# A change to a kernel

A Trainium2 kernel in raw Bass for eight cores. Each change is traced through the code before it is run; then its result is given, and at the end why.

## The inputs

From the reference program:

~~~python
kernel_name = 'mk_prb_d1_jaxref_1024_598236'
def setup_inputs(seed: int = 0):
    np.random.seed(seed)
    _w = jnp.asarray
    def _L0_attn_setup():
        import jax, jax.numpy as jnp
        import numpy as np
        D = 1024
        key = jax.random.key(seed)
        ks = jax.random.split(key, 7)
        s = D ** (-0.5)
        return {'x': jax.random.normal(ks[0], (8, 2048, D), dtype=jnp.float32), 'Wq': jax.random.normal(ks[1], (D, D), dtype=jnp.float32) * s, 'bq': jax.random.normal(ks[2], (D,), dtype=jnp.float32) * 0.01, 'Wk': jax.random.normal(ks[3], (D, D), dtype=jnp.float32) * s, 'bk': jax.random.normal(ks[4], (D,), dtype=jnp.float32) * 0.01, 'Wv': jax.random.normal(ks[5], (D, D), dtype=jnp.float32) * s, 'bv': jax.random.normal(ks[6], (D,), dtype=jnp.float32) * 0.01}
    _L0_attn_in = _L0_attn_setup()
    def _L0_ffn_setup():
        import jax, jax.numpy as jnp
        import numpy as np
        B, S, H, E = (2, 8192, 1024, 8)
        SCALE = 0.5
        key = jax.random.key(seed)
        k1, k2 = jax.random.split(key)
        x = jax.random.normal(k1, (B, S, H), dtype=jnp.float32)
        gate_w = jax.random.normal(k2, (E, H), dtype=jnp.float32) * 0.02
        coeff = SCALE * (1.0 + 0.05 * jnp.arange(E, dtype=jnp.float32))
        expert_w = coeff[:, None, None] * jnp.eye(H, dtype=jnp.float32)
        return {'x': x, 'gate_w': gate_w, 'expert_w': expert_w}
    _L0_ffn_in = _L0_ffn_setup()
    _d = {
        "L0_attn_x": _L0_attn_in["x"],
        "L0_attn_Wq": _L0_attn_in["Wq"],
        "L0_attn_bq": _L0_attn_in["bq"],
        "L0_attn_Wk": _L0_attn_in["Wk"],
        "L0_attn_bk": _L0_attn_in["bk"],
        "L0_attn_Wv": _L0_attn_in["Wv"],
        "L0_attn_bv": _L0_attn_in["bv"],
        "L0_ffn_gate_w": _L0_ffn_in["gate_w"],
        "L0_ffn_expert_w": _L0_ffn_in["expert_w"],
    }
    _x0 = _d["L0_attn_x"]
    _d["L0_attn_x"] = jax.random.normal(jax.random.fold_in(jax.random.key(seed), 1), (8, 4096, 1024), dtype=_x0.dtype)
    del _x0
    return _d
~~~

## The kernel

This version passes the check below. Parts that the changes do not touch are left out, as marked.

~~~python
import contextlib
import numpy as np
import ml_dtypes
import concourse.bass as bass
import concourse.mybir as mybir
from concourse.bass_utils import run_bass_kernel_spmd
F32 = mybir.dt.float32
BF16 = mybir.dt.bfloat16
U32 = mybir.dt.uint32
U8 = mybir.dt.uint8
Act = mybir.ActivationFunctionType
Alu = mybir.AluOpType
AX = mybir.AxisListType.X
S = 4096
D = 1024
E = 8
NT = S // 128
NB = S // 256
NP = 16 * NB
LEAD = 20
NX = 39
C0 = 104
R0 = 90
ROUTE_AT = {R0 + s: k for k, s in enumerate((0, 2, 3, 4, 5, 6, 7, 9))}
PRE = 8
G0 = -16
def half(n):
    return 2 * C0 + 1 + 8 * n
def units_before(c):
    if c <= 0:
        return PRE + max(0, c - G0) * 5 // 8
    return min(4 * NT, units_before(0) + c * 5 // 4)
def early(i):
    return i % 2 == 0 and 12 <= i
T_AT = {half(n): n for n in range(NX)}
H0_AT = {half(n) + 2: n for n in range(NX)}
H1_AT = {half(n) + 4: n for n in range(NX)}
BASE_AT = {c + 1: u // 4 for c in range(G0, NP)
           for u in range(units_before(c), units_before(c + 1)) if u % 4 == 3}
BASE_AT[-LEAD] = 1
LAST = max(NP, half(NX - 1) // 2 + 6)
GROUPS = [(i,) for i in range(4)] + [(i, i + 1) for i in range(4, NT, 2)]
STAT_AFTER = {2: 4, 3: 5, 4: 6, 5: 7}
STAT_AFTER.update({i: i // 2 + 5 for i in range(6, NT - 6, 2)})
def sub_step(b, k):
    return 16 * b + (-3, -2, -1)[k] if k < 3 else 16 * b + 2 * k - 5
SUB_AT = {sub_step(b, k): 8 * b + k for b in range(NB) for k in range(8)}
def build_nc():
    nc = bass.Bass("TRN2", target_bir_lowering=False, dynamic_dma_scratch_size=4096)
    def ext(name, shape, dt=F32):
        return nc.dram_tensor(name, shape, dt, kind="ExternalInput").ap()
# ... lines 52 to 56 left out
    gw_h = ext("gwb", [128, E * D])
# ... lines 58 to 66 left out
    out_h = nc.dram_tensor("out", [S + 128, D], F32, kind="ExternalOutput").ap()
    s_Q = nc.dram_tensor("s_Q", [NB, 128, 2048], BF16, kind="Internal").ap()
    s_xnb = nc.dram_tensor("s_xnb", [S + 128, D], BF16, kind="Internal").ap()
    s_W = nc.dram_tensor("s_W", [E * 256, 4096], BF16, kind="Internal").ap()
    base = 4224
    RB = base + 131072
    def at(name, shape, dt, off):
        return nc.alloc_sbuf_tensor_at(name, shape, dt, offset=off)
    V = at("V", [128, NT * D], BF16, base)
    xnT = at("xnT", [128, NT * D], BF16, base + 65536)
# ... lines 77 to 81 left out
    ZB = RB + 61440
# ... lines 83 to 88 left out
    xnb = at("xnb", [128, 4 * D], BF16, RB + 73728)
# ... lines 90 to 92 left out
    px1 = at("px1", [128, 3 * D], F32, RB + 49152)
    G1 = at("G1", [128, 3 * D], F32, ZB)
    G2 = at("G2", [128, 4 * D], F32, ZB + 12288)
    px = at("px", [128, 2 * D], F32, ZB)
    xn2 = at("xn2", [128, 2 * D], BF16, ZB + 8192)
    rc = at("rc_s", [128, 288], F32, ZB)
    tri = at("tri_s", [128, 256], BF16, ZB + 1152)
    mxr = at("mxr", [128, 32], F32, ZB + 1664)
# ... lines 101 to 117 left out
    xg = at("xg", [128, D], BF16, ZB + 16384)
    xgT = at("xgT", [128, D], BF16, ZB + 18432)
    ye = at("ye", [128, 2 * D], F32, ZB + 20480)
    SB = ZB + 28672
    ident = at("ident", [128, 128], F32, SB)
    identb = at("identb", [128, 128], BF16, SB + 512)
    logit = at("logit", [128, 256], F32, SB + 768)
    mv = at("mv", [128, 64], F32, SB + 1792)
    cq = at("cq", [128, 32], F32, SB + 1792)
    nmean = at("nmean", [128, 32], F32, SB + 2048)
    rstd = at("rstd", [128, 32], F32, SB + 2176)
    nmr = at("nmr", [128, 32], F32, SB + 2304)
# ... lines 130 to 133 left out
    vb = at("vb", [128, 9], F32, SB + 2592)
# ... lines 135 to 139 left out
    linv = at("linv", [128, 2], F32, SB + 2816)
# ... lines 141 to 144 left out
    V3 = V[:].rearrange("p (t f) -> p t f", t=NT)
# ... lines 146 to 148 left out
    EPS, ZERO, ONE = cst[:, 0:1], cst[:, 1:2], cst[:, 2:3]
# ... lines 150 to 152 left out
    def slot(j):
        o = 512 * (j % LEAD)
        return ring[:, o:o + 512]
    def ptile(c, t, q):
        o = 1024 * (c % LEAD) + 256 * t + 128 * q
        return ringP[:, o:o + 128]
    with contextlib.ExitStack() as es:
        def sem(name):
            return es.enter_context(nc.semaphore(name))
        pO = [es.enter_context(nc.psum_tensor(f"pO{q}", [128, D], F32)) for q in range(2)]
        pS = es.enter_context(nc.psum_tensor("pS", [128, D], F32))
        pM = es.enter_context(nc.psum_tensor("pM", [128, 512], F32))
        pE = es.enter_context(nc.psum_tensor("pE", [128, 512], F32))
        pMb = pM[:].bitcast(BF16)
        pEb = pE[:].bitcast(BF16)
# ... lines 168 to 177 left out
        a_rstd = sem("a_rstd")
        p_nmr = sem("p_nmr")
        a_xnb = sem("a_xnb")
        a_xn2 = sem("a_xn2")
        st_xnb = [sem(f"st_xnb{p}") for p in range(2)]
        t_tp = sem("t_tp")
        a_xnT = sem("a_xnT")
        t_V = sem("t_V")
        v_V = sem("v_V")
        t_u = sem("t_u")
# ... lines 188 to 191 left out
        t_M = sem("t_M")
        a_M = sem("a_M")
        t_vb = sem("t_vb")
        v_vb = sem("v_vb")
        t_Q = sem("t_Q")
        a_Q = sem("a_Q")
        st_Q = [sem(f"st_Q{p}") for p in range(2)]
# ... lines 199 to 201 left out
        ld_g2 = sem("ld_g2")
        ld_g7 = sem("ld_g7")
        v_g2 = sem("v_g2")
        ld_rx = [sem(f"ld_rx{p}") for p in range(2)]
        v_rd = sem("v_rd")
        p_rs1 = sem("p_rs1")
        a_base = sem("a_base")
        st_base = [sem(f"st_base{p}") for p in range(2)]
        ld_Qb = [sem(f"ld_Qb{p}") for p in range(2)]
        t_S = sem("t_S")
        a_S = sem("a_S")
# ... lines 213 to 217 left out
        v_sub = sem("v_sub")
        a_P = sem("a_P")
        t_PV = sem("t_PV")
        p_add = sem("p_add")
        p_sum = sem("p_sum")
        p_fold = sem("p_fold")
        t_l = sem("t_l")
        v_l = sem("v_l")
        a_O = sem("a_O")
        st_out = sem("st_out")
# ... lines 228 to 238 left out
        t_H = sem("t_H")
        a_y = sem("a_y")
        st_y = [sem(f"st_y{p}") for p in range(2)]
        blk = es.enter_context(nc.Block("main"))
        @blk.sync
        def _(sy):
            def load_x(i):
                p = i % 6
                sy.dma_start(xin[:, p * D:(p + 1) * D],
                             x_h[i * 128:(i + 1) * 128, :]).then_inc(ld_x[p], 16)
            def g_row(e):
                return gw_h[:, e * D:(e + 1) * D]
            load_x(0)
# ... lines 252 to 262 left out
            def x_used(i):
                sy.wait_ge(a_xnb, i + 1)
                if early(i):
                    sy.wait_ge(v_x, (i - 12) // 2 + 1)
            for i in range(NT - 6):
                x_used(i)
                load_x(i + 6)
                if i == 3:
                    sy.dma_start(gx[:], g_row(1)).then_inc(ld_gx, 16)
                    sy.dma_start(g0x[:], g_row(0)).then_inc(ld_gx, 16)
            def load_px(i):
                p = (i + 2) % 3
                if i >= 3:
                    sy.wait_ge(v_pd, i - 2)
                sy.dma_start(px1[:, p * D:(p + 1) * D],
                             x_h[i * 128:(i + 1) * 128, :]).then_inc(ld_px[p], 16)
            for i in (26, 27, 28, 29):
                x_used(i)
            load_px(0)
            for k, e in ((2, 0), (0, 2), (1, 3)):
                sy.dma_start(G1[:, k * D:(k + 1) * D], g_row(e)).then_inc(ld_g1, 16)
            x_used(30)
            load_px(1)
            x_used(31)
            for i in range(2, NT):
                load_px(i)
                if i == 5:
                    sy.wait_ge(t_tp, NT)
                    sy.wait_ge(v_V, NT)
                    for k in range(3):
                        sy.dma_start(G2[:, k * D:(k + 1) * D],
                                     g_row(4 + k)).then_inc(ld_g2, 16)
            sy.dma_start(s_xnb[S:S + 128, :], zb_h).then_inc(ld_z, 16)
            sy.dma_start(out_h[S:S + 128, :], zf_h).then_inc(ld_z, 16)
            def load_rx(i):
                p = i % 2
                if i >= 2:
                    sy.wait_ge(st_base[p], 16 * (i // 2))
                sy.dma_start(px[:, p * D:(p + 1) * D],
                             x_h[i * 128:(i + 1) * 128, :]).then_inc(ld_rx[p], 16)
            sy.wait_ge(v_pd, NT)
            sy.dma_start(G2[:, 3 * D:4 * D], g_row(7)).then_inc(ld_g7, 16)
            load_rx(0)
            load_rx(1)
            for i in range(NT):
                p = i % 2
                sy.wait_ge(a_base, i + 1)
                sy.dma_start(out_h[i * 128:(i + 1) * 128, :],
                             px[:, p * D:(p + 1) * D]).then_inc(st_base[p], 16)
                sy.dma_start(s_xnb[i * 128:(i + 1) * 128, :],
                             xn2[:, p * D:(p + 1) * D]).then_inc(st_xnb[p], 16)
                if i + 2 < NT:
                    load_rx(i + 2)
            for p in range(2):
                sy.wait_ge(st_base[p], 16 * 16)
                sy.wait_ge(st_xnb[p], 16 * 16)
            sy.dma_start(rc[:], rc_h).then_inc(ld_rc, 16)
            sy.dma_start(tri[:], tri_h).then_inc(ld_rc, 16)
            sy.wait_ge(ld_z, 32)
        @blk.gpsimd
        def _(g):
            def load_wqk(n):
                wt, wh = (Wq, wq_h) if n < 8 else (Wk, wk_h)
                k = n % 8
                g.dma_start(wt[:, k * D:(k + 1) * D],
                            wh[k * 128:(k + 1) * 128, :]).then_inc(ld_wqk, 16)
            g.wait_ge(ld_x[0], 16)
            for k in range(8):
                g.dma_start(Wv[:, k * D:(k + 1) * D],
                            wv_h[k * 128:(k + 1) * 128, :]).then_inc(ld_wv[k], 16)
            for k, ts in enumerate(GROUPS):
                g.wait_ge(a_rstd, k + 1)
                cs = slice(ts[0], ts[-1] + 1)
                g.tensor_tensor(nmr[:, cs], nmean[:, cs], rstd[:, cs],
                                op=Alu.mult).then_inc(p_nmr, 1)
                if k >= 5:
                    load_wqk(k - 5)
# ... lines 340 to 343 left out
            g.tensor_scalar(rs1[:], rstd[:], 1.0, 1.0, op0=Alu.mult,
                            op1=Alu.add).then_inc(p_rs1, 1)
            def cast_w(n):
                r = slice(64 * n, 64 * n + 64)
                g.dma_start(s_W[r, :].rearrange("r (k f) -> (r k) f", f=D),
                            ew_h[r, :].rearrange("r (k f) -> (r k) f", f=D)
                            ).then_inc(cw, 16)
            adds = 0
            def psum(G):
# ... lines 353 to 360 left out
                else:
                    g.wait_ge(p_sum, G)
                    g.tensor_tensor(acc[:], acc[:], P0, op=Alu.add).then_inc(p_add, 1)
                    adds += 1
                    g.wait_ge(p_add, adds)
                    g.tensor_tensor(acc[:], acc[:], P1, op=Alu.add).then_inc(p_sum, 1)
                if G % 8 == 7:
                    g.wait_ge(p_sum, G + 1)
                    g.tensor_tensor(acc[:, 0:256], acc[:, 0:256], acc[:, 256:512],
                                    op=Alu.add).then_inc(p_fold, 1)
            added = 0
            scattered = 0
            def all_scattered():
                if scattered >= 1:
                    g.wait_ge(st_y[0], 16 * ((scattered + 1) // 2))
                if scattered >= 2:
                    g.wait_ge(st_y[1], 16 * (scattered // 2))
            def add_out(b, q):
                i = 2 * b + q
                g.wait_ge(a_O, i + 1)
                g.dma_start(out_h[i * 128:(i + 1) * 128, :], stag[:, q * D:(q + 1) * D],
                            accum_op=Alu.add).then_inc(st_out, 16)
            def gather_w(n, h):
                if n >= 1:
                    g.wait_ge(t_H, 2 * (n - 1) + h + 1)
                g.indirect_dma_start(
                    We[:, h * 4096:(h + 1) * 4096], None,
                    s_W, bass.IndirectOffsetOnAxis(widx[:, 2 * n + h:2 * n + h + 1], 0)
                ).then_inc(ld_w[h], 16)
            def gather_x(n):
                if n >= 1:
                    g.wait_ge(t_xT, n)
                g.indirect_dma_start(
                    xg[:], None, s_xnb, bass.IndirectOffsetOnAxis(perm[:, n:n + 1], 0)
                ).then_inc(ld_xg, 16)
            def scatter_y(n):
                g.wait_ge(a_y, 2 * n + 2)
                g.wait_ge(st_out, 16 * added)
                all_scattered()
                g.indirect_dma_start(
                    out_h, bass.IndirectOffsetOnAxis(perm[:, n:n + 1], 0),
                    ye[:, (n % 2) * D:(n % 2 + 1) * D], None,
                    compute_op=Alu.add).then_inc(st_y[n % 2], 16)
            for c in range(-LEAD, LAST + 1):
                G = (c + 3) // 2
                if c % 2 == 1 and 0 <= G < 8 * NB and G % 8 > 1:
                    psum(G)
# ... lines 408 to 413 left out
                    cast_w(n)
                if c == R0 + 10:
                    g.wait_ge(v_perm, 1)
                    for p in range(2):
                        g.wait_ge(st_xnb[p], 16 * 16)
                    g.wait_ge(ld_z, 32)
                    gather_x(0)
                    g.wait_ge(v_perm, 2)
                    g.wait_ge(cw, 16 * 32)
                    gather_w(0, 0)
                    gather_w(0, 1)
                    for p in range(2):
                        g.wait_ge(st_base[p], 16 * 16)
                for h in (2 * c - 1, 2 * c):
                    if h in T_AT and T_AT[h] + 1 < NX:
                        gather_x(T_AT[h] + 1)
                    if h in H0_AT and H0_AT[h] + 1 < NX:
                        gather_w(H0_AT[h] + 1, 0)
                    if h in H1_AT and H1_AT[h] + 1 < NX:
                        gather_w(H1_AT[h] + 1, 1)
                for h in (2 * c - 2, 2 * c - 1):
                    if h in H1_AT:
                        scatter_y(H1_AT[h])
                        scattered += 1
                if c % 16 == 0 and 16 <= c <= NP:
                    b = c // 16 - 1
                    for p in range(2):
                        g.wait_ge(st_base[p], 16 * (b + 1))
                    all_scattered()
                    add_out(b, 0)
                    add_out(b, 1)
                    added += 2
            g.wait_ge(st_out, 32 * NB)
            g.wait_ge(st_y[0], 16 * 20)
            g.wait_ge(st_y[1], 16 * 19)
        @blk.vector
        def _(v):
# ... lines 451 to 453 left out
            v.memset(logit[:], 0.0)
            def stat(k):
                ts = GROUPS[k]
                for i in ts:
                    p = i % 6
                    v.wait_ge(ld_x[p], 16 * (i // 6 + 1))
                    if i >= 4:
                        v.drain()
                    for h in range(2):
                        o = (i % 4) * 12 + 6 * h
                        v.bn_stats(st6[:, o:o + 6],
                                   xin[:, p * D + h * 512:p * D + (h + 1) * 512])
                v.drain()
                for i in ts:
                    o = (i % 4) * 12
                    v.bn_aggr(mv[:, 2 * i:2 * i + 2], st6[:, o:o + 12])
                v.drain()
                a, b = ts[0], ts[-1] + 1
                mvk = mv[:, 2 * a:2 * b].rearrange("p (i m) -> p i m", m=2)
                v.tensor_scalar(nmean[:, a:b], mvk[:, :, 0], -1.0, None,
                                op0=Alu.mult).then_inc(v_stat, 1)
            def unit(xt, row, i, out):
                v.drain()
                v.scalar_tensor_tensor(dump[:], xt, nmean[:, i:i + 1], row,
                                       op0=Alu.add, op1=Alu.mult, accum_out=out)
            def pass1(i):
                p = (i + 2) % 3
                v.wait_ge(ld_px[p], 16 * (i // 3 + 1))
                xt = px1[:, p * D:(p + 1) * D]
                if not early(i):
                    unit(xt, gx[:], i, logit[:, 8 * i + 1:8 * i + 2])
                unit(xt, G1[:, 0:D], i, logit[:, 8 * i + 2:8 * i + 3])
                unit(xt, G1[:, D:2 * D], i, logit[:, 8 * i + 3:8 * i + 4])
                v.drain()
                v.sem_inc(v_pd, 1)
            for k in range(4):
                stat(k)
            v.wait_ge(ld_bv, 16)
            pV = [pO[0], pO[1], pS]
            for i in range(NT):
                v.wait_ge(t_V, i + 1)
                v.tensor_tensor(V[:, i * D:(i + 1) * D], pV[i % 3][:], bvb[:],
                                op=Alu.add).then_inc(v_V, 1)
                if i in STAT_AFTER:
                    stat(STAT_AFTER[i])
                if i == 6:
                    v.wait_ge(ld_gx, 32)
                    v.tensor_tensor(gx[:], gx[:], g0x[:], op=Alu.subtract).then_inc(v_gx, 1)
                if i == 8:
# ... lines 503 to 517 left out
                    pass1(0)
            for i in range(1, NT):
                pass1(i)
                if i == 9:
                    v.wait_ge(t_vb, 1)
                    v.tensor_copy(vb[:], pM[:, 0:9])
                    v.drain()
                    v.tensor_scalar(cq[:], pM[:, 16:48], vb[:, 8:9], None,
                                    op0=Alu.add).then_inc(v_vb, 1)
            v.wait_ge(ld_g2, 48)
            for k in range(4):
                if k == 3:
                    v.wait_ge(ld_g7, 16)
                op = v.tensor_tensor(G2[:, k * D:(k + 1) * D], G2[:, k * D:(k + 1) * D],
                                     G1[:, 2 * D:3 * D], op=Alu.subtract)
            op.then_inc(v_g2, 1)
            def unit2(u):
                i, r = divmod(u, 4)
                p = i % 2
                if r == 0:
                    v.wait_ge(ld_rx[p], 16 * (i // 2 + 1))
                unit(px[:, p * D:(p + 1) * D], G2[:, r * D:(r + 1) * D], i,
                     logit[:, 8 * i + 4 + r:8 * i + 5 + r])
                if r == 3:
                    v.drain()
                    v.sem_inc(v_rd, 1)
# ... lines 544 to 561 left out
            def rowmax(b):
                v.wait_ge(t_mT, b + 1)
                v.tensor_reduce(mx[:], pM[:, 0:256].rearrange("p (q k) -> p q k", q=2),
                                axis=AX, op=Alu.max)
                v.drain()
                v.tensor_tensor(mx[:], mx[:], cq[:, 2 * b:2 * b + 2], op=Alu.add)
                v.drain()
                v.tensor_tensor(mx[:], mx[:], cq[:, 2 * b:2 * b + 2],
                                op=Alu.subtract).then_inc(v_mx, 1)
            def sub(G):
                if G % 8 == 0:
                    v.wait_ge(t_mB, G // 8 + 1)
                o = 512 * ((2 * G) % LEAD)
                s4 = ring[:, o:o + 1024].rearrange("p (t q) -> p t q", t=4)
                v.tensor_tensor(s4, s4, pM[:, 256:512].unsqueeze(1).to_broadcast([128, 4, 256]),
                                op=Alu.subtract).then_inc(v_sub, 1)
# ... lines 578 to 592 left out
            def mid(ap, n):
                return ap.unsqueeze(1).to_broadcast([128, n, ap.shape[1]])
            def last(ap, n):
                return ap.unsqueeze(2).to_broadcast([128, ap.shape[1], n])
# ... lines 597 to 681 left out
            for c in range(-LEAD, LAST + 1):
                if c % 16 == 14 and 0 <= c < NP:
                    v.wait_ge(t_l, c // 16 + 1)
                    v.reciprocal(linv[:], pM[:, 0:2]).then_inc(v_l, 1)
                first = c in SUB_AT and SUB_AT[c] % 8 == 0
                if c in SUB_AT and not first:
# ... lines 688 to 695 left out
                    unit2(u)
                if c in ROUTE_AT:
                    route(ROUTE_AT[c])
        @blk.scalar
        def _(a):
            a.wait_ge(v_cst, 1)
            a.activation(lnv[:, 0:1], EPS, Act.Ln, bias=EPS, scale=1.0)
            def small(k):
                b, e = GROUPS[k][0], GROUPS[k][-1] + 1
                a.wait_ge(v_stat, k + 1)
                mvk = mv[:, 2 * b:2 * e].rearrange("p (i m) -> p i m", m=2)
                a.drain()
                a.activation(lnv[:, 0:e - b], mvk[:, :, 1], Act.Ln, bias=EPS, scale=1.0)
                a.drain()
                a.activation(rstd[:, b:e], lnv[:, 0:e - b], Act.Exp, bias=ZERO,
                             scale=-0.5).then_inc(a_rstd, 1)
            def norm(i):
                if i < 4:
                    a.wait_ge(p_nmr, i + 1)
                elif i % 2 == 0:
                    a.wait_ge(p_nmr, i // 2 + 3)
                if i >= 4:
                    a.wait_ge(t_tp, i - 3)
                a.activation(xnb[:, (i % 4) * D:(i % 4 + 1) * D],
                             xin[:, (i % 6) * D:(i % 6 + 1) * D], Act.Identity,
                             bias=nmr[:, i:i + 1], scale=rstd[:, i:i + 1]
                             ).then_inc(a_xnb, 1)
            tpb = [pMb, pEb]
            def keep(i):
                a.wait_ge(t_tp, i + 1)
                a.copy(xnT[:, i * D:(i + 1) * D], tpb[i % 2][:]).then_inc(a_xnT, 1)
            small(0)
            norm(0)
            small(1)
            norm(1)
            keep(0)
            small(2)
            norm(2)
            keep(1)
            small(3)
            norm(3)
            keep(2)
            keep(3)
            small(4)
            norm(4)
            norm(5)
# ... lines 742 to 752 left out
            a.wait_ge(t_u, 1)
            a.copy(ub[:], pM[:, 48:56]).then_inc(a_u, 1)
            pX = [pO[0], pO[1], pS]
            for c in range(8):
                a.wait_ge(t_M, c + 1)
                a.copy(Mt[:, c * D:(c + 1) * D], pX[c % 3][:]).then_inc(a_M, 1)
            bank = [pO[0][:, 0:512], pO[0][:, 512:D], pO[1][:, 0:512], pO[1][:, 512:D],
                    pS[:, 0:512], pS[:, 512:D]]
            a.wait_ge(p_rs1, 1)
            def base(i):
                p = i % 2
                a.wait_ge(v_rd, i + 1)
                if i >= 2:
                    a.wait_ge(st_xnb[p], 16 * (i // 2))
                xp = px[:, p * D:(p + 1) * D]
                a.activation(xn2[:, p * D:(p + 1) * D], xp, Act.Identity,
                             bias=nmr[:, i:i + 1], scale=rstd[:, i:i + 1]
                             ).then_inc(a_xn2, 1)
                a.wait_ge(a_xn2, i + 1)
                a.activation(xp, xp, Act.Identity, bias=nmr[:, i:i + 1],
                             scale=rs1[:, i:i + 1]).then_inc(a_base, 1)
            a.wait_ge(v_vb, 1)
            for k in range(64):
                gq, j = divmod(k, 8)
                a.wait_ge(t_Q, k + 1)
# ... lines 778 to 784 left out
                a.activation(dst, bank[k % 6].rearrange("p (a q) -> p a q", a=2),
                             Act.Identity, bias=vb[:, j:j + 1], scale=1.0).then_inc(a_Q, 1)
                if j == 7 and gq >= 1:
                    a.wait_ge(a_Q, k + 1)
# ... lines 789 to 794 left out
            def evict_x(n):
                a.wait_ge(t_xT, n + 1)
                if n >= 1:
                    a.wait_ge(t_H, 2 * n)
                a.copy(xgT[:], pEb[:]).then_inc(a_xT, 1)
            def evict_y(n, h):
                a.wait_ge(t_H, 2 * n + h + 1)
                if n >= 2 and h == 0:
                    a.wait_ge(st_y[n % 2], 16 * (n // 2))
                o = (n % 2) * D + h * 512
                a.copy(ye[:, o:o + 512], pE[:]).then_inc(a_y, 1)
            def evict_job(h):
                if h in T_AT:
                    evict_x(T_AT[h])
                if h in H0_AT:
                    evict_y(H0_AT[h], 0)
                if h in H1_AT:
                    evict_y(H1_AT[h], 1)
            for c in range(-LEAD, LAST + 1):
                if c % 16 == 15 and 0 <= c < NP:
                    b = c // 16
                    a.wait_ge(v_l, b + 1)
                    a.wait_ge(t_PV, c + 1)
                    if b >= 1:
                        a.wait_ge(st_out, 32 * b)
                    for q in range(2):
                        a.activation(stag[:, q * D:(q + 1) * D], pO[q][:], Act.Copy,
                                     bias=0.0, scale=linv[:, q:q + 1]).then_inc(a_O, 1)
                evict_job(2 * c)
                j = c + LEAD
                if j < NP:
# ... lines 826 to 828 left out
                    if j == 8:
                        a.wait_ge(st_Q[1], 32 * 4)
                        a.wait_ge(st_Q[0], 32 * 3)
                    a.copy(slot(j), pS[:, (j % 2) * 512:(j % 2 + 1) * 512]).then_inc(a_S, 1)
                    if j % 16 == 15 and j // 16 + 2 < NB:
                        b = j // 16 + 2
                        a.dma_start(Qb[:, (b % 2) * 2048:(b % 2 + 1) * 2048],
                                    s_Q[b]).then_inc(ld_Qb[b % 2], 16)
                if c - 1 in SUB_AT:
                    G = SUB_AT[c - 1]
# ... lines 839 to 843 left out
                    a.activation(dst, src, Act.Exp, bias=ZERO,
                                 scale=1.0 / 32.0).then_inc(a_P, 1)
                evict_job(2 * c + 1)
                if c in BASE_AT:
                    base(BASE_AT[c])
        @blk.tensor
        def _(t):
            t.wait_ge(ld_id, 16)
            tpb = [pMb, pEb]
            def turn(i):
                t.wait_ge(a_xnb, i + 1)
                if i >= 2:
                    t.wait_ge(a_xnT, i - 1)
                for dc in range(8):
                    tr = t.transpose(tpb[i % 2][:, dc * 128:(dc + 1) * 128],
                                     xnb[:, (i % 4) * D + dc * 128:
                                         (i % 4) * D + (dc + 1) * 128], identb[:])
                tr.then_inc(t_tp, 1)
            pX = [pO[0], pO[1], pS]
            def vmm(i, dc):
                for h in range(2):
                    mm = t.matmul(pX[i % 3][:, h * 512:(h + 1) * 512], xnT4[:, i, dc, :],
                                  Wv[:, dc * D + h * 512:dc * D + (h + 1) * 512],
                                  start=(dc == 0), stop=(dc == 7))
                return mm
            for i in range(4):
                turn(i)
            t.wait_ge(a_xnT, 3)
            for dc in range(8):
                t.wait_ge(ld_wv[dc], 16)
                for i in range(3):
                    mm = vmm(i, dc)
                    if dc == 7:
                        mm.then_inc(t_V, 1)
            for i in range(3, NT):
                if i + 1 < NT:
                    turn(i + 1)
                t.wait_ge(a_xnT, i + 1)
                t.wait_ge(v_V, i - 2)
                for dc in range(8):
                    mm = vmm(i, dc)
                mm.then_inc(t_V, 1)
            t.wait_ge(ld_wqk, 256)
            t.wait_ge(v_pre, 1)
            for j in range(8):
                for ec in range(8):
                    mm = t.matmul(pM[:, 48 + j:49 + j],
                                  Wq[:, ec * D + j * 128:ec * D + (j + 1) * 128],
                                  bkb[:, ec:ec + 1], start=(ec == 0), stop=(ec == 7))
            mm.then_inc(t_u, 1)
            for c in range(8):
                if c < 3:
                    t.wait_ge(v_V, (NT - 1, NT, NT - 2)[c])
                else:
                    t.wait_ge(a_M, c - 2)
                for h in range(2):
                    for ec in range(8):
                        mm = t.matmul(pX[c % 3][:, h * 512:(h + 1) * 512],
                                      Wq[:, ec * D + c * 128:ec * D + (c + 1) * 128],
                                      Wk[:, ec * D + h * 512:ec * D + (h + 1) * 512],
                                      start=(ec == 0), stop=(ec == 7))
                mm.then_inc(t_M, 1)
            t.wait_ge(a_u, 1)
            for j in range(8):
# ... lines 908 to 930 left out
            def scores(j):
# ... lines 932 to 938 left out
                for kt in range(2):
                    o = (j % 2) * 512 + kt * 256
                    for dc in range(8):
                        mm = t.matmul(pS[:, o:o + 256], xnT4[:, 2 * k + kt, dc, :],
                                      Qb4[:, b % 2, dc, :], start=(dc == 0), stop=(dc == 7))
                mm.then_inc(t_S, 1)
            def pv(c):
                b, k = divmod(c, 16)
                if k % 2 == 0:
                    t.wait_ge(a_P, c // 2 + 1)
                if k == 0:
                    t.wait_ge(a_O, 2 * b - 1) if b else t.wait_ge(a_Q, 64)
                for kt in range(2):
                    for q in range(2):
                        if k + kt == 0 and q == 1 and b:
                            t.wait_ge(a_O, 2 * b)
                        for h in range(2):
                            mm = t.matmul(pO[q][:, h * 512:(h + 1) * 512], ptile(c, kt, q),
                                          V3[:, 2 * k + kt, h * 512:(h + 1) * 512],
                                          start=(k + kt == 0), stop=(k == 15 and kt == 1))
                mm.then_inc(t_PV, 1)
            def turn_xg(n):
                t.wait_ge(ld_xg, 16 * (n + 1))
                t.wait_ge(a_y, 2 * n) if n else t.wait_ge(v_perm, 1)
                for dc in range(8):
                    tr = t.transpose(pEb[:, dc * 128:(dc + 1) * 128],
                                     xg[:, dc * 128:(dc + 1) * 128], identb[:])
                tr.then_inc(t_xT, 1)
            def expert(n, h):
                t.wait_ge(ld_w[h], 16 * (n + 1))
                t.wait_ge(a_xT, n + 1) if h == 0 else t.wait_ge(a_y, 2 * n + 1)
                for dc in range(8):
                    mm = t.matmul(pE[:], xgT[:, dc * 128:(dc + 1) * 128],
                                  We[:, h * 4096 + dc * 512:h * 4096 + (dc + 1) * 512],
                                  start=(dc == 0), stop=(dc == 7))
                mm.then_inc(t_H, 1)
            def job(h):
                if h in T_AT:
                    turn_xg(T_AT[h])
                if h in H0_AT:
                    expert(H0_AT[h], 0)
                if h in H1_AT:
                    expert(H1_AT[h], 1)
            for c in range(-LEAD, LAST + 1):
# ... lines 983 to 988 left out
                if (c + 4) % 16 == 0 and 0 <= b < NB:
                    t.wait_ge(v_fold, b + 1)
                    if b == 0:
                        t.wait_ge(v_vb, 1)
                    else:
                        t.wait_ge(v_sub, 8 * b)
                    if b >= 2:
# ... lines 996 to 1031 left out
    def arr(n):
        return np.asarray(inputs[n], f32)
# ... lines 1034 to 1066 left out
_NC_CACHE = {}
# ... lines 1068 to 1080 left out
    if S not in _NC_CACHE:
# ... lines 1082 to 1086 left out
~~~

## The check

Each version is built for the chip and then run in the instruction-level simulator with its race detector on. The run must end, and the outputs must be finite and agree with the reference within bounds. A version can fail by a data race, a semaphore race, a deadlock, NaN or inf, wrong values, a read of memory that it has not written, or a refusal by the build. The simulator fills memory that was never written with NaN and refuses most reads of bytes that still belong to an earlier tile.

## Change 1, to the kernel above

~~~diff
--- before.py
+++ after.py
@@ -23,9 +23,9 @@
 R0 = 90
 ROUTE_AT = {R0 + s: k for k, s in enumerate((0, 2, 3, 4, 5, 6, 7, 9))}
 PRE = 8
-G0 = -16
+G0 = -LEAD
 def half(n):
-    return 2 * C0 + 1 + 8 * n
+    return 2 * C0 + 1 + 29 * n // 4
 def units_before(c):
     if c <= 0:
         return PRE + max(0, c - G0) * 5 // 8
@@ -40,7 +40,7 @@
 BASE_AT[-LEAD] = 1
 LAST = max(NP, half(NX - 1) // 2 + 6)
 GROUPS = [(i,) for i in range(4)] + [(i, i + 1) for i in range(4, NT, 2)]
-STAT_AFTER = {2: 4, 3: 5, 4: 6, 5: 7}
+STAT_AFTER = {2: 5, 3: 6, 4: 7}
 STAT_AFTER.update({i: i // 2 + 5 for i in range(6, NT - 6, 2)})
 def sub_step(b, k):
     return 16 * b + (-3, -2, -1)[k] if k < 3 else 16 * b + 2 * k - 5
@@ -93,8 +93,7 @@
     px1 = at("px1", [128, 3 * D], F32, RB + 49152)
     G1 = at("G1", [128, 3 * D], F32, ZB)
     G2 = at("G2", [128, 4 * D], F32, ZB + 12288)
-    px = at("px", [128, 2 * D], F32, ZB)
-    xn2 = at("xn2", [128, 2 * D], BF16, ZB + 8192)
+    px = at("px", [128, 3 * D], F32, ZB)
     rc = at("rc_s", [128, 288], F32, ZB)
     tri = at("tri_s", [128, 256], BF16, ZB + 1152)
     mxr = at("mxr", [128, 32], F32, ZB + 1664)
@@ -118,6 +117,7 @@
     xg = at("xg", [128, D], BF16, ZB + 16384)
     xgT = at("xgT", [128, D], BF16, ZB + 18432)
     ye = at("ye", [128, 2 * D], F32, ZB + 20480)
+    fin = at("fin", [128, 2 * D], F32, ZB)
     SB = ZB + 28672
     ident = at("ident", [128, 128], F32, SB)
     identb = at("identb", [128, 128], BF16, SB + 512)
@@ -178,9 +178,9 @@
         a_rstd = sem("a_rstd")
         p_nmr = sem("p_nmr")
         a_xnb = sem("a_xnb")
-        a_xn2 = sem("a_xn2")
-        st_xnb = [sem(f"st_xnb{p}") for p in range(2)]
+        st_xnb = [sem(f"st_xnb{p}") for p in range(4)]
         t_tp = sem("t_tp")
+        v_xnT = sem("v_xnT")
         a_xnT = sem("a_xnT")
         t_V = sem("t_V")
         v_V = sem("v_V")
@@ -192,7 +192,8 @@
         t_M = sem("t_M")
         a_M = sem("a_M")
         t_vb = sem("t_vb")
-        v_vb = sem("v_vb")
+        a_vb = sem("a_vb")
+        a_cq = sem("a_cq")
         t_Q = sem("t_Q")
         a_Q = sem("a_Q")
         st_Q = [sem(f"st_Q{p}") for p in range(2)]
@@ -202,11 +203,11 @@
         ld_g2 = sem("ld_g2")
         ld_g7 = sem("ld_g7")
         v_g2 = sem("v_g2")
-        ld_rx = [sem(f"ld_rx{p}") for p in range(2)]
+        ld_rx = [sem(f"ld_rx{p}") for p in range(3)]
         v_rd = sem("v_rd")
         p_rs1 = sem("p_rs1")
         a_base = sem("a_base")
-        st_base = [sem(f"st_base{p}") for p in range(2)]
+        st_base = [sem(f"st_base{p}") for p in range(3)]
         ld_Qb = [sem(f"ld_Qb{p}") for p in range(2)]
         t_S = sem("t_S")
         a_S = sem("a_S")
@@ -218,6 +219,10 @@
         v_sub = sem("v_sub")
         a_P = sem("a_P")
         t_PV = sem("t_PV")
+        t_last = sem("t_last")
+        ld_fin = sem("ld_fin")
+        v_fin = sem("v_fin")
+        st_fin = sem("st_fin")
         p_add = sem("p_add")
         p_sum = sem("p_sum")
         p_fold = sem("p_fold")
@@ -264,10 +269,15 @@
                 sy.wait_ge(a_xnb, i + 1)
                 if early(i):
                     sy.wait_ge(v_x, (i - 12) // 2 + 1)
+            def store_xn(i):
+                p = i % 4
+                sy.dma_start(s_xnb[i * 128:(i + 1) * 128, :],
+                             xnb[:, p * D:(p + 1) * D]).then_inc(st_xnb[p], 16)
             for i in range(NT - 6):
                 x_used(i)
                 load_x(i + 6)
-                if i == 3:
+                store_xn(i)
+                if i == 5:
                     sy.dma_start(gx[:], g_row(1)).then_inc(ld_gx, 16)
                     sy.dma_start(g0x[:], g_row(0)).then_inc(ld_gx, 16)
             def load_px(i):
@@ -278,47 +288,54 @@
                              x_h[i * 128:(i + 1) * 128, :]).then_inc(ld_px[p], 16)
             for i in (26, 27, 28, 29):
                 x_used(i)
+                store_xn(i)
             load_px(0)
             for k, e in ((2, 0), (0, 2), (1, 3)):
                 sy.dma_start(G1[:, k * D:(k + 1) * D], g_row(e)).then_inc(ld_g1, 16)
             x_used(30)
             load_px(1)
+            store_xn(30)
             x_used(31)
+            store_xn(31)
             for i in range(2, NT):
                 load_px(i)
-                if i == 5:
-                    sy.wait_ge(t_tp, NT)
-                    sy.wait_ge(v_V, NT)
-                    for k in range(3):
-                        sy.dma_start(G2[:, k * D:(k + 1) * D],
-                                     g_row(4 + k)).then_inc(ld_g2, 16)
             sy.dma_start(s_xnb[S:S + 128, :], zb_h).then_inc(ld_z, 16)
             sy.dma_start(out_h[S:S + 128, :], zf_h).then_inc(ld_z, 16)
             def load_rx(i):
-                p = i % 2
-                if i >= 2:
-                    sy.wait_ge(st_base[p], 16 * (i // 2))
+                p = i % 3
+                if i >= 3:
+                    sy.wait_ge(st_base[p], 16 * (i // 3))
                 sy.dma_start(px[:, p * D:(p + 1) * D],
                              x_h[i * 128:(i + 1) * 128, :]).then_inc(ld_rx[p], 16)
             sy.wait_ge(v_pd, NT)
             sy.dma_start(G2[:, 3 * D:4 * D], g_row(7)).then_inc(ld_g7, 16)
             load_rx(0)
             load_rx(1)
+            sy.wait_ge(v_g2, 1)
+            load_rx(2)
             for i in range(NT):
-                p = i % 2
+                p = i % 3
                 sy.wait_ge(a_base, i + 1)
                 sy.dma_start(out_h[i * 128:(i + 1) * 128, :],
                              px[:, p * D:(p + 1) * D]).then_inc(st_base[p], 16)
-                sy.dma_start(s_xnb[i * 128:(i + 1) * 128, :],
-                             xn2[:, p * D:(p + 1) * D]).then_inc(st_xnb[p], 16)
-                if i + 2 < NT:
-                    load_rx(i + 2)
-            for p in range(2):
-                sy.wait_ge(st_base[p], 16 * 16)
-                sy.wait_ge(st_xnb[p], 16 * 16)
+                if i + 3 < NT:
+                    load_rx(i + 3)
+            for p in range(3):
+                sy.wait_ge(st_base[p], 16 * ((NT + 2 - p) // 3))
             sy.dma_start(rc[:], rc_h).then_inc(ld_rc, 16)
             sy.dma_start(tri[:], tri_h).then_inc(ld_rc, 16)
             sy.wait_ge(ld_z, 32)
+            sy.wait_ge(t_H, 2 * NX)
+            for p in range(2):
+                sy.wait_ge(st_y[p], 16 * ((NX + 1 - p) // 2))
+            for q in range(2):
+                sy.dma_start(fin[:, q * D:(q + 1) * D],
+                             out_h[S - 256 + q * 128:S - 128 + q * 128, :]).then_inc(ld_fin, 16)
+            for q in range(2):
+                sy.wait_ge(v_fin, q + 1)
+                sy.dma_start(out_h[S - 256 + q * 128:S - 128 + q * 128, :],
+                             fin[:, q * D:(q + 1) * D]).then_inc(st_fin, 16)
+            sy.wait_ge(st_fin, 32)
         @blk.gpsimd
         def _(g):
             def load_wqk(n):
@@ -331,6 +348,8 @@
                 g.dma_start(Wv[:, k * D:(k + 1) * D],
                             wv_h[k * 128:(k + 1) * 128, :]).then_inc(ld_wv[k], 16)
             for k, ts in enumerate(GROUPS):
+                if k < 4:
+                    continue
                 g.wait_ge(a_rstd, k + 1)
                 cs = slice(ts[0], ts[-1] + 1)
                 g.tensor_tensor(nmr[:, cs], nmean[:, cs], rstd[:, cs],
@@ -378,6 +397,7 @@
             def add_out(b, q):
                 i = 2 * b + q
                 g.wait_ge(a_O, i + 1)
+                g.wait_ge(st_base[i % 3], 16 * (i // 3 + 1))
                 g.dma_start(out_h[i * 128:(i + 1) * 128, :], stag[:, q * D:(q + 1) * D],
                             accum_op=Alu.add).then_inc(st_out, 16)
             def gather_w(n, h):
@@ -401,6 +421,7 @@
                     out_h, bass.IndirectOffsetOnAxis(perm[:, n:n + 1], 0),
                     ye[:, (n % 2) * D:(n % 2 + 1) * D], None,
                     compute_op=Alu.add).then_inc(st_y[n % 2], 16)
+            pending = []
             for c in range(-LEAD, LAST + 1):
                 G = (c + 3) // 2
                 if c % 2 == 1 and 0 <= G < 8 * NB and G % 8 > 1:
@@ -414,36 +435,38 @@
                     cast_w(n)
                 if c == R0 + 10:
                     g.wait_ge(v_perm, 1)
-                    for p in range(2):
-                        g.wait_ge(st_xnb[p], 16 * 16)
+                    for p in range(4):
+                        g.wait_ge(st_xnb[p], 16 * 8)
                     g.wait_ge(ld_z, 32)
                     gather_x(0)
                     g.wait_ge(v_perm, 2)
                     g.wait_ge(cw, 16 * 32)
                     gather_w(0, 0)
                     gather_w(0, 1)
-                    for p in range(2):
-                        g.wait_ge(st_base[p], 16 * 16)
+                    for p in range(3):
+                        g.wait_ge(st_base[p], 16 * ((NT + 2 - p) // 3))
+                if c % 16 == 0 and 16 <= c < NP:
+                    pending.append(c // 16 - 1)
+                due = pending and not C0 <= c <= half(NX - 1) // 2
                 for h in (2 * c - 1, 2 * c):
                     if h in T_AT and T_AT[h] + 1 < NX:
                         gather_x(T_AT[h] + 1)
                     if h in H0_AT and H0_AT[h] + 1 < NX:
                         gather_w(H0_AT[h] + 1, 0)
+                        due = pending
                     if h in H1_AT and H1_AT[h] + 1 < NX:
                         gather_w(H1_AT[h] + 1, 1)
+                if due:
+                    b = pending.pop()
+                    all_scattered()
+                    add_out(b, 0)
+                    add_out(b, 1)
+                    added += 2
                 for h in (2 * c - 2, 2 * c - 1):
                     if h in H1_AT:
                         scatter_y(H1_AT[h])
                         scattered += 1
-                if c % 16 == 0 and 16 <= c <= NP:
-                    b = c // 16 - 1
-                    for p in range(2):
-                        g.wait_ge(st_base[p], 16 * (b + 1))
-                    all_scattered()
-                    add_out(b, 0)
-                    add_out(b, 1)
-                    added += 2
-            g.wait_ge(st_out, 32 * NB)
+            g.wait_ge(st_out, 32 * (NB - 1))
             g.wait_ge(st_y[0], 16 * 20)
             g.wait_ge(st_y[1], 16 * 19)
         @blk.vector
@@ -488,6 +511,11 @@
                 v.sem_inc(v_pd, 1)
             for k in range(4):
                 stat(k)
+            for i in range(4):
+                v.wait_ge(t_tp, i + 1)
+                v.tensor_copy(xnT[:, i * D:(i + 1) * D], (pMb, pEb)[i % 2][:]
+                              ).then_inc(v_xnT, 1)
+            stat(4)
             v.wait_ge(ld_bv, 16)
             pV = [pO[0], pO[1], pS]
             for i in range(NT):
@@ -496,7 +524,7 @@
                                 op=Alu.add).then_inc(v_V, 1)
                 if i in STAT_AFTER:
                     stat(STAT_AFTER[i])
-                if i == 6:
+                if i == 7:
                     v.wait_ge(ld_gx, 32)
                     v.tensor_tensor(gx[:], gx[:], g0x[:], op=Alu.subtract).then_inc(v_gx, 1)
                 if i == 8:
@@ -518,12 +546,7 @@
                     pass1(0)
             for i in range(1, NT):
                 pass1(i)
-                if i == 9:
-                    v.wait_ge(t_vb, 1)
-                    v.tensor_copy(vb[:], pM[:, 0:9])
-                    v.drain()
-                    v.tensor_scalar(cq[:], pM[:, 16:48], vb[:, 8:9], None,
-                                    op0=Alu.add).then_inc(v_vb, 1)
+            v.wait_ge(a_cq, 1)
             v.wait_ge(ld_g2, 48)
             for k in range(4):
                 if k == 3:
@@ -533,9 +556,9 @@
             op.then_inc(v_g2, 1)
             def unit2(u):
                 i, r = divmod(u, 4)
-                p = i % 2
+                p = i % 3
                 if r == 0:
-                    v.wait_ge(ld_rx[p], 16 * (i // 2 + 1))
+                    v.wait_ge(ld_rx[p], 16 * (i // 3 + 1))
                 unit(px[:, p * D:(p + 1) * D], G2[:, r * D:(r + 1) * D], i,
                      logit[:, 8 * i + 4 + r:8 * i + 5 + r])
                 if r == 3:
@@ -696,6 +719,12 @@
                     unit2(u)
                 if c in ROUTE_AT:
                     route(ROUTE_AT[c])
+            v.wait_ge(ld_fin, 32)
+            for q in range(2):
+                v.wait_ge(t_last, q + 1)
+                v.scalar_tensor_tensor(fin[:, q * D:(q + 1) * D], pO[q][:], linv[:, q:q + 1],
+                                       fin[:, q * D:(q + 1) * D], op0=Alu.mult,
+                                       op1=Alu.add).then_inc(v_fin, 1)
         @blk.scalar
         def _(a):
             a.wait_ge(v_cst, 1)
@@ -711,11 +740,15 @@
                              scale=-0.5).then_inc(a_rstd, 1)
             def norm(i):
                 if i < 4:
-                    a.wait_ge(p_nmr, i + 1)
+                    a.drain()
+                    a.activation(nmr[:, i:i + 1], nmean[:, i:i + 1], Act.Copy, bias=0.0,
+                                 scale=rstd[:, i:i + 1])
+                    a.drain()
                 elif i % 2 == 0:
-                    a.wait_ge(p_nmr, i // 2 + 3)
+                    a.wait_ge(p_nmr, i // 2 - 1)
                 if i >= 4:
                     a.wait_ge(t_tp, i - 3)
+                    a.wait_ge(st_xnb[i % 4], 16 * (i // 4))
                 a.activation(xnb[:, (i % 4) * D:(i % 4 + 1) * D],
                              xin[:, (i % 6) * D:(i % 6 + 1) * D], Act.Identity,
                              bias=nmr[:, i:i + 1], scale=rstd[:, i:i + 1]
@@ -724,18 +757,9 @@
             def keep(i):
                 a.wait_ge(t_tp, i + 1)
                 a.copy(xnT[:, i * D:(i + 1) * D], tpb[i % 2][:]).then_inc(a_xnT, 1)
-            small(0)
-            norm(0)
-            small(1)
-            norm(1)
-            keep(0)
-            small(2)
-            norm(2)
-            keep(1)
-            small(3)
-            norm(3)
-            keep(2)
-            keep(3)
+            for i in range(4):
+                small(i)
+                norm(i)
             small(4)
             norm(4)
             norm(5)
@@ -753,6 +777,12 @@
             a.wait_ge(t_u, 1)
             a.copy(ub[:], pM[:, 48:56]).then_inc(a_u, 1)
             pX = [pO[0], pO[1], pS]
+            a.wait_ge(v_V, NT)
+            for p in range(4):
+                a.wait_ge(st_xnb[p], 16 * 8)
+            for k in range(3):
+                a.dma_start(G2[:, k * D:(k + 1) * D],
+                            gw_h[:, (4 + k) * D:(5 + k) * D]).then_inc(ld_g2, 16)
             for c in range(8):
                 a.wait_ge(t_M, c + 1)
                 a.copy(Mt[:, c * D:(c + 1) * D], pX[c % 3][:]).then_inc(a_M, 1)
@@ -760,18 +790,15 @@
                     pS[:, 0:512], pS[:, 512:D]]
             a.wait_ge(p_rs1, 1)
             def base(i):
-                p = i % 2
                 a.wait_ge(v_rd, i + 1)
-                if i >= 2:
-                    a.wait_ge(st_xnb[p], 16 * (i // 2))
-                xp = px[:, p * D:(p + 1) * D]
-                a.activation(xn2[:, p * D:(p + 1) * D], xp, Act.Identity,
-                             bias=nmr[:, i:i + 1], scale=rstd[:, i:i + 1]
-                             ).then_inc(a_xn2, 1)
-                a.wait_ge(a_xn2, i + 1)
+                xp = px[:, (i % 3) * D:(i % 3 + 1) * D]
                 a.activation(xp, xp, Act.Identity, bias=nmr[:, i:i + 1],
                              scale=rs1[:, i:i + 1]).then_inc(a_base, 1)
-            a.wait_ge(v_vb, 1)
+            a.wait_ge(t_vb, 1)
+            a.copy(vb[:], pM[:, 0:9]).then_inc(a_vb, 1)
+            a.wait_ge(a_vb, 1)
+            a.activation(cq[:], pM[:, 16:48], Act.Identity, bias=vb[:, 8:9],
+                         scale=1.0).then_inc(a_cq, 1)
             for k in range(64):
                 gq, j = divmod(k, 8)
                 a.wait_ge(t_Q, k + 1)
@@ -811,7 +838,7 @@
                 if h in H1_AT:
                     evict_y(H1_AT[h], 1)
             for c in range(-LEAD, LAST + 1):
-                if c % 16 == 15 and 0 <= c < NP:
+                if c % 16 == 15 and 0 <= c < NP - 1:
                     b = c // 16
                     a.wait_ge(v_l, b + 1)
                     a.wait_ge(t_PV, c + 1)
@@ -852,8 +879,10 @@
             tpb = [pMb, pEb]
             def turn(i):
                 t.wait_ge(a_xnb, i + 1)
-                if i >= 2:
-                    t.wait_ge(a_xnT, i - 1)
+                if i >= 6:
+                    t.wait_ge(a_xnT, i - 5)
+                elif i >= 2:
+                    t.wait_ge(v_xnT, i - 1)
                 for dc in range(8):
                     tr = t.transpose(tpb[i % 2][:, dc * 128:(dc + 1) * 128],
                                      xnb[:, (i % 4) * D + dc * 128:
@@ -866,23 +895,27 @@
                                   Wv[:, dc * D + h * 512:dc * D + (h + 1) * 512],
                                   start=(dc == 0), stop=(dc == 7))
                 return mm
-            for i in range(4):
+            for i in range(3):
                 turn(i)
-            t.wait_ge(a_xnT, 3)
+            t.wait_ge(v_xnT, 3)
             for dc in range(8):
                 t.wait_ge(ld_wv[dc], 16)
+                if dc == 4:
+                    turn(3)
                 for i in range(3):
                     mm = vmm(i, dc)
                     if dc == 7:
                         mm.then_inc(t_V, 1)
             for i in range(3, NT):
-                if i + 1 < NT:
+                if 3 < i < NT - 1:
                     turn(i + 1)
-                t.wait_ge(a_xnT, i + 1)
+                t.wait_ge(v_xnT, 4) if i == 3 else t.wait_ge(a_xnT, i - 3)
                 t.wait_ge(v_V, i - 2)
                 for dc in range(8):
                     mm = vmm(i, dc)
                 mm.then_inc(t_V, 1)
+                if i == 3:
+                    turn(4)
             t.wait_ge(ld_wqk, 256)
             t.wait_ge(v_pre, 1)
             for j in range(8):
@@ -948,6 +981,16 @@
                     t.wait_ge(a_P, c // 2 + 1)
                 if k == 0:
                     t.wait_ge(a_O, 2 * b - 1) if b else t.wait_ge(a_Q, 64)
+                if c == NP - 1:
+                    for q in range(2):
+                        for kt in range(2):
+                            for h in range(2):
+                                mm = t.matmul(pO[q][:, h * 512:(h + 1) * 512],
+                                              ptile(c, kt, q),
+                                              V3[:, 2 * k + kt, h * 512:(h + 1) * 512],
+                                              start=False, stop=(kt == 1))
+                        mm.then_inc(t_last, 1)
+                    return
                 for kt in range(2):
                     for q in range(2):
                         if k + kt == 0 and q == 1 and b:
@@ -989,7 +1032,7 @@
                 if (c + 4) % 16 == 0 and 0 <= b < NB:
                     t.wait_ge(v_fold, b + 1)
                     if b == 0:
-                        t.wait_ge(v_vb, 1)
+                        t.wait_ge(a_cq, 1)
                     else:
                         t.wait_ge(v_sub, 8 * b)
                     if b >= 2:
~~~

### Trace

1. The hunks, in order.
- Constants: G0 = -20, `half(n)` spaced 29/4, STAT_AFTER shifted.
- SBUF: `px` gets 3 slots (ZB..ZB+12288), `xn2` goes, `fin` is at ZB..ZB+8192.
- Semaphores: `a_xn2` and `v_vb` go. `v_xnT`, `a_vb`, `a_cq`, `t_last`, `ld_fin`, `v_fin` and `st_fin` arrive. `st_xnb` becomes 4, `ld_rx` and `st_base` 3.
- Sync: stores `xnb` to `s_xnb` directly, no longer loads G2[0:3], and adds a `fin` round trip for the last 256 rows.
- GpSimd: skips nmr groups 0..3 and defers `add_out` through `pending`.
- Vector: copies xnT tiles 0..3, drops vb/cq, and combines `pO` with `fin` at the end.
- Scalar: computes nmr 0..3, vb and cq, loads G2, and skips the last stag eviction.
- Tensor: reorders turns and splits pv(255) by q.

2. Do the renumbered counts agree? `a_xnT` now counts from tile 4. vmm(4) waits `a_xnT` 1 and vmm(31) waits 28, both i-3. turn(6) waits `a_xnT` 1, which is tile 4, the last user of pM. turn(5) waits `v_xnT` 4, which is tile 3 in pE. turn(2) waits `v_xnT` 1. Each bank is free before it is rewritten. `p_nmr` for tile 4 is 4//2-1 = 1 and for tile 30 is 14, against 14 groups. These match.

3. Can the start deadlock? turn(3) sits at dc == 4 and needs norm(3) and `v_xnT` 2. The vector copies tiles 0..3 after stats 0..3, then runs stat(4), then V(0). Tensor reaches `t_V` 1 without needing any stat past 3. stat(5) follows V(2), and V(3) needs only `v_xnT` 4 and `v_V` 1. stat(7) follows V(4), which needs keep(4), whose input turn(4) comes right after vmm(3). The loop at lines 742 to 752 is left out, but nothing printed closes a cycle.

4. norm(i) now waits `st_xnb[i % 4]` at 16*(i//4), the store of tile i-4. That store follows `x_used(i-4)`, which for an even tile from 12 on needs `v_x`. stat of tiles i+6 and i+7 runs inside vector iteration i and already needed `load_x(i+6)` after that same `v_x`. So `v_x` for tile i comes before that point, well ahead of norm(i+4). At most one store per slot is in flight, and 8 per slot gives 128, the value awaited.

5. nmr for i < 4: `Act.Copy` with bias 0.0 and a per-partition scale is the form already used with `linv`. Drains stand before and after it, and `nmean` is ordered by `v_stat`.

6. G2[0:3] covers ZB+12288..24576, over `xnb` at ZB+12288..20480. The scalar queue waits `v_V` NT, which follows vmm(31) and so every transpose on TensorE's in-order matmuls. It also waits all four `st_xnb` at 128, so the xnb readers are done.

7. `px` slot 2 is ZB+8192..12288, the old G1[2]. The last reader is the G2 subtraction, and `load_rx(2)` waits `v_g2`. Slot 0 is reloaded for i=3 after `st_base[0]` 16. The final waits are 11, 11 and 10 stores. i=31 is slot 1, store 11, and `add_out` would ask 16*(31//3+1) = 176. Fine.

8. cq shares bytes with `mv`. The vector's reads of mv precede `v_stat`, which the scalar engine waited for in `small`. vb goes through `a_vb` before it is a bias. Tensor's first later write for b = 0 waits `a_cq`, and the vector waits it too before rowmax. Closed.

9. `pending`: b = 0..5 are popped at c = 16..96. half(38) = 209+275 = 484, so the window is 104..242. At c=240, H0 for n=37 is h = 477+2 = 479 = 2c-1, so b=14 pops there. That gives 15 pops, 480 = 32*15. H0 recurs within 4 steps, so each pop comes before the scalar step that awaits `st_out` 32*b. Every scatter waits 16*added, and every add_out waits all scatters. No cycle shows.

10. Units: units_before(-20) = 8 and units_before(0) = 20. Unit 127 falls at c = 86, so base(31) is at 87, before R0 = 90. All vector units are over by then. The last sub is sub_step(15,7) = 240+9 = 249.

11. The `fin` load: rows 3840..4095 are read after `st_y` 20 and 19 completions and all `st_base`. `add_out` for b=15 no longer exists. The route's scratch at ZB is done by way of `v_perm`, the gathers, `t_H` and `st_y`. Scratch lines 101 to 117 are partly left out.

12. The vector tail: who orders `linv`? At c = 254 the vector issues `v.reciprocal(linv[:], pM[:, 0:2]).then_inc(v_l, 1)`. By step 10 there is no sub, unit or route at c = 254, 255 or 256. The next printed vector work is `v.wait_ge(ld_fin, 32)`, `v.wait_ge(t_last, q + 1)`, then `scalar_tensor_tensor` with `linv[:, q:q + 1]` as pointer scalar. No `v.drain()` and no vector wait on `v_l` stands between.

13. Do those waits carry the order by another engine? `ld_fin` comes from sync after `t_H` 78 and `st_y`, work of c up to 245, before this reciprocal. `t_last` comes from pv(255), which waits `a_P`. The scalar wait `v_l` b+1 = 16 sat at c = 255 and is now skipped by `c < NP - 1`. Tensor's pM work for a next block at c = 252 would be b = 16, excluded by `b < NB`. So no printed wait ever asks for `v_l` 16.

14. Does program order suffice? The Trainium skill's page "VectorE: DVE Perf Modes" says the pipeline flush does not make a same-engine read-after-write safe, and that a `[P,1]` value read as the next op's scalar operand was stale. It names a semaphore or an intervening op as remedies. This kernel drains before each such use: stat, cq before, rowmax, unit. Waits handled by the sequencer on semaphores unrelated to the reciprocal do not amount to its completion. So `linv` written by the reciprocal and read by the combine is unordered. Lines 688 to 695 are left out and might hold a drain, though their visible end is the unit loop.

15. pv(255): q outer, `start=False`, `stop` at kt 1. `pO[0]` is read by vector while `pO[1]` is written, in separate banks. `fin` in place is the same element pattern. Values are consistent.

16. Weighing: counts, slots, DRAM order and the deferred adds close. What remains is the unordered read of `linv` at the tail, where the removed scalar eviction was the only awaiter of `v_l` 16. The forecast is a data race on `linv`. A hidden drain would be what turns it into a pass.

Verdict before the run: it fails with a data race (chance of passing: 30 in 100).

### Result

The version failed with a data race.

~~~text
RaceCondition: Single-core race (core 0)
READ(linv_106) without proper synchronization with prior op WRITE(linv_106) which is DVE instruction #889, but this READ is only synchronized with DVE instructions through #888.
Prior Instruction I-3973 : DVE Reciprocal out=[dt.float32@linv_106_set:[[2, 128], [1, 2]]] in=[dt.float32@pM_set:[[512, 128], [1, 2]]]  update:S[v_l]++1
Current Instruction I-3976 : DVE TensorScalarPtr out=[dt.float32@fin_87_set:[[2048, 128], [1, 1024]]] in=[dt.float32@pO0_set:[[1024, 128], [1, 1024]], dt.float32@linv_106_set:[[2, 128], [1, 1]], dt.float32@fin_87_set:[[2048, 128], [1, 1024]]] op0=AluOpType.mult reverse0=False op1=AluOpType.add reverse1=False apply_transpose=False is_tensor_scalar_addr=False is_scalar_tensor_tensor=True is_tensor_tensor_scan=False negate_second_output=False  update:S[v_fin]++1
~~~

## Trying a fix

Steps 12 to 14 found this fault. I-3973 is the tail's last `v.reciprocal(linv[:], pM[:, 0:2])`, DVE instruction #889 with `v_l`++1; I-3976 is the first `fin` combine, which reads `linv` ordered only through #888. A wait on `v_l` at 16 is missing.

~~~diff
--- before.py
+++ after.py
@@ -720,4 +720,5 @@
                 if c in ROUTE_AT:
                     route(ROUTE_AT[c])
+            v.wait_ge(v_l, NB)
             v.wait_ge(ld_fin, 32)
             for q in range(2):
~~~

`v_l` gains one count per reciprocal, at c = 14 to 254, so `NB` = 16 is reached exactly by the last one, which the same queue issued earlier; the wait cannot deadlock on its own. It orders `linv` for both combines. `pO` is ordered by `t_last` and `fin` by `ld_fin`. The remaining risk is a second fault behind this one: the order of `fin` over the route scratch, or the final stores, in left-out lines. Chance of passing: 85 in 100.

The patched version passed the check.

The run confirms that the wait on `v_l` at `NB` was the missing order, and that no second fault in the checker's reach lay behind it; the patched version was not run on a chip. The patch cures the fault: the read now follows the reciprocal's completion. It adds no other order and gives up no part of the change. The one wait stands before the `q` loop and serves both combines, and no other printed place shows the same slip.

## Why change 1 failed

Program order on VectorE does not make a read-after-write safe. The Trainium skill's page "VectorE: DVE Perf Modes" has a `[P,1]` result used as the next op's scalar operand measured stale. Before the change the reader was ScalarE, behind `a.wait_ge(v_l, b + 1)`. On a chip the hazard is of that kind, though the waits for the last matmuls may leave the reciprocal time to land.

The trace in hindsight. The trace forecast the right fault, by the reported pair. Steps 12 to 14 decided it. Recounted: half(38) = 484, 15 pops and `st_out` 480, unit 127 at c = 86, last sub at 249, and 14 groups for `p_nmr` all hold. One clause of step 13 is false: pv(255) does not itself wait for `a_P`, since `if k % 2 == 0` skips the wait at `k = 15`. The last such wait is in pv(254), earlier in the same TensorE program, so the conclusion stands.

Step 13's "b = 16, excluded" rested on the left-out definition of `b` in the tensor loop, and step 12 on the left-out vector lines before `unit2(u)`. The message settles both: no hidden drain or wait covered the last reciprocal. The patched version, which differs by the one wait on `v_l`, shows that the checker accepts the other areas closed in steps 2 to 11 and 15.

To carry over. When the consumer of a VectorE or ScalarE result moves from another engine onto the engine that wrote it, check that a drain, or a wait from which the producer's completion follows, stands between the two. The old cross-engine wait leaves with the old consumer, and waits on unrelated semaphores do not replace it.
